# Separate SBUF tiles for the last block's values, with the loads and matmuls of that block moved onto them

A Trainium2 kernel in raw Bass, reviewed for correctness before it was run.

## The reference

~~~python
import numpy as np
import jax
import jax.numpy as jnp
def _softmax(x, axis=-1):
    return jax.nn.softmax(x, axis=axis)
def _gelu(x):
    return jax.nn.gelu(x, approximate=True)
def _silu(x):
    return jax.nn.silu(x)
def _sigmoid(x):
    return jax.nn.sigmoid(x)
def _layernorm(x, axis=-1, eps=1e-05):
    m = jnp.mean(x, axis=axis, keepdims=True)
    v = jnp.var(x, axis=axis, keepdims=True)
    return (x - m) / jnp.sqrt(v + eps)
def _scatter_add(tgt, idx, src, axis=0):
    return tgt.at[idx].add(src)
def _segment_sum(src, seg, n):
    return jax.ops.segment_sum(src, seg, n)
kernel_name = 'mk_rec_standalone_d1_rec_r8_fbc810'
def setup_inputs(seed: int=0):
    np.random.seed(seed)
    _w = jnp.asarray
    def _rec_inputs():
        import jax
        import jax.numpy as jnp
        _rk = jax.random.key(seed)
        r_target_key = -0.00154741 + 1.00114 * jax.random.normal(jax.random.fold_in(_rk, 1), (512, 64), jnp.float32)
        r_item_keys = -0.00010897 + 0.999902 * jax.random.normal(jax.random.fold_in(_rk, 2), (512, 200, 64), jnp.float32)
        r_item_values = 0.000157846 + 1.00013 * jax.random.normal(jax.random.fold_in(_rk, 3), (512, 200, 64), jnp.float32)
        r_mask = jax.random.randint(jax.random.fold_in(_rk, 4), (512, 200), 0, 2, jnp.int32)
        return (r_target_key, r_item_keys, r_item_values, r_mask)
    r_target_key, r_item_keys, r_item_values, r_mask = _rec_inputs()
    def _L0_rec_setup():
        import jax, jax.numpy as jnp
        import numpy as np
        B, L, D = (512, 200, 64)
        key = jax.random.key(seed)
        ks = jax.random.split(key, 7)
        target_key = jax.random.normal(ks[0], (B, D), dtype=jnp.float32)
        item_keys = jax.random.normal(ks[1], (B, L, D), dtype=jnp.float32)
        item_values = jax.random.normal(ks[2], (B, L, D), dtype=jnp.float32)
        mask = jax.random.randint(ks[3], (B, L), 0, 2, dtype=jnp.int32)
        scale = 1.0 / np.sqrt(D)
        W_target = jax.random.uniform(ks[4], (D, D), jnp.float32, -scale, scale)
        W_item = jax.random.uniform(ks[5], (D, D), jnp.float32, -scale, scale)
        W_value = jax.random.uniform(ks[6], (D, D), jnp.float32, -scale, scale)
        return {'target_key': target_key, 'item_keys': item_keys, 'item_values': item_values, 'mask': mask, 'W_target': W_target, 'W_item': W_item, 'W_value': W_value}
    _L0_rec_all = _L0_rec_setup()
    _L0_rec_in = {k: v for k, v in _L0_rec_all.items() if k in ('W_target', 'W_item', 'W_value')}
    del _L0_rec_all
    return {'r_target_key': r_target_key, 'r_item_keys': r_item_keys, 'r_item_values': r_item_values, 'r_mask': r_mask, 'L0_rec_W_target': _L0_rec_in['W_target'], 'L0_rec_W_item': _L0_rec_in['W_item'], 'L0_rec_W_value': _L0_rec_in['W_value']}
def reference(r_target_key, r_item_keys, r_item_values, r_mask, L0_rec_W_target, L0_rec_W_item, L0_rec_W_value):
    import jax
    import jax.numpy as jnp
    def _L0_rec_ref(target_key, item_keys, item_values, mask, W_target, W_item, W_value):
        import jax, jax.numpy as jnp
        import numpy as np
        B, L, D = (512, 200, 64)
        scaler = jnp.float32(D) ** 0.5
        q = target_key @ W_target.T
        k = jnp.einsum('bld,ed->ble', item_keys, W_item)
        v = jnp.einsum('bld,ed->ble', item_values, W_value)
        scores = jnp.einsum('bd,bld->bl', q, k) / scaler
        scores = scores + -100000000.0 * (1.0 - mask.astype(scores.dtype))
        w = jax.nn.softmax(scores, axis=1)
        return jnp.einsum('bl,bld->bd', w, v)
    y = _L0_rec_ref(r_target_key, r_item_keys, r_item_values, r_mask, L0_rec_W_target, L0_rec_W_item, L0_rec_W_value)
    return y
_drawn_inputs = setup_inputs
def setup_inputs(seed=0):
    import zlib
    import numpy as np
    out = dict(_drawn_inputs(seed))
    spreads = {}
    factors = {}
    for name, (base, spread) in spreads.items():
        noise = np.random.default_rng([zlib.crc32(name.encode()), seed]).standard_normal(out[name].shape)
        drawn = base * np.exp(spread * noise) if base else spread * noise
        out[name] = jnp.asarray(drawn.astype(out[name].dtype))
    for name, factor in factors.items():
        out[name] = (out[name] * factor).astype(out[name].dtype)
    return out
~~~

## The kernel before

This version passed the check below.

~~~python
from contextlib import ExitStack
import concourse.bass as bass
from concourse import mybir
ALU = mybir.AluOpType
ACT = mybir.ActivationFunctionType
F32 = mybir.dt.float32
AX_X = mybir.AxisListType.X
P = 128
GRP = 4
GU = P // GRP
NT = 2
QUADS = GU // 4
QUADS_T = QUADS // NT
OCT = 8
OCTS = GU // OCT
OCTS_T = OCTS // NT
PAIRS_T = GU // 2 // NT
FULL = 128
HALF = 64
EIGHTH = 8
REPS = P // EIGHTH
PITCH_Q = GU + 4
PITCH_O = GU + OCT
PITCH_OH = GU + 2 * OCT
PITCH_P = GU + 2
LATE = GU // NT
QUARTER = 32
MASKED = 1.0e8
ROUND = 16
def masked_attention_kernel(nc, first, keys, values_a, values_b, out):
    B, D = out.shape
    L = FULL + HALF + EIGHTH
    NBLK = B // P
    VB = 2 * D
    OB = OCT * D
    QB = 2 * L
    KCOLS = QUADS_T * GRP * QB
    W_TARGET = KCOLS
    W_ITEM = W_TARGET + D
    TARGETS = W_ITEM + D
    W_VALUE = TARGETS + B // 2
    MASK = W_VALUE + D
    FIRST = MASK + NBLK * L
    assert tuple(first.shape) == (P, FIRST)
    assert 2 * D == P and B == 4 * P
    A_HALF = OB
    A_FULL = A_HALF + GRP * OB
    A_COLS = A_FULL + OCTS_T * GRP * OB
    B_FULL = GRP * OB
    B_COLS = B_FULL + OCTS_T * GRP * OB
    CUTS = (0, 5, 7, PAIRS_T)
    out_blocks = out.rearrange("(n u) d -> n u d", u=P)
    with ExitStack() as ctx:
        def sb(name, shape, dt=F32):
            return ctx.enter_context(nc.sbuf_tensor(name, shape, dt))
        def psum(name, shape):
            return ctx.enter_context(nc.psum_tensor(name, shape, F32))
        def sem(name):
            return ctx.enter_context(nc.semaphore(name))
        key_room = sb("key_room", [P, KCOLS + FIRST])
        first_tile = key_room[:, KCOLS:]
        key_slot = (key_room[:, KCOLS:2 * KCOLS], key_room[:, 0:KCOLS])
        w_target = first_tile[:, W_TARGET:W_ITEM]
        w_item = first_tile[:, W_ITEM:TARGETS]
        targets = first_tile[:, TARGETS:W_VALUE]
        w_value_twice = first_tile[:, W_VALUE:MASK]
        mask = first_tile[:, MASK:FIRST].bitcast(mybir.dt.int32)
        value_a = sb("value_a", [P, A_COLS])
        value_b = sb("value_b", [P, B_COLS])
        w_both = sb("w_both", [P, 2 * D])
        mask_bias = sb("mask_bias", [P, NBLK, L])
        ident = sb("ident", [P, P])
        own_octet = sb("own_octet", [P, GRP, NT, OCTS_T, OCT])
        place_in_quad = sb("place_in_quad", [P, 4])
        in_pair = sb("in_pair", [P, 2])
        parity = sb("parity", [P, 2])
        in_octet = sb("in_octet", [P, OCT])
        sta_query = sb("sta_query", [P, GRP, QUADS, PITCH_Q])
        sta_full = sb("sta_full", [P, GRP, OCTS, PITCH_O])
        sta_half = sb("sta_half", [P, GRP, NT, PITCH_OH])
        sta_eighth = sb("sta_eighth", [P, P])
        late_full = sb("late_full", [P, GRP, LATE + PAIRS_T * PITCH_P])
        late_single = sb("late_single", [P, GRP, 2 * GU])
        w_value_other = sb("w_value_other", [P, D])
        second_biased = sb("second_biased", [P, L])
        biased = sb("biased", [P, L])
        neg_max = sb("neg_max", [P, 1])
        expd = sb("expd", [P, L])
        half_twice = sb("half_twice", [P, 2, HALF])
        eighth_again = sb("eighth_again", [P, REPS, EIGHTH])
        exp_sum = sb("exp_sum", [P, NBLK])
        inv_sum = sb("inv_sum", [P, NBLK])
        context_slots = sb("context_slots", [P, OCT, D])
        context = sb("context", [P, D])
        context_even = sb("context_even", [P, D])
        context_rest = sb("context_rest", [P, D])
        turned_rest = sb("turned_rest", [P, D])
        turned_single = sb("turned_single", [P, D])
        context_t = sb("context_t", [D, P])
        result = sb("result", [P, NBLK, D])
        ps_query = [psum(f"ps_query{h}", [P, B // 2]) for h in range(2)]
        ps_scores = psum("ps_scores", [P, 512])
        ps_turn_full = psum("ps_turn_full", [P, 512])
        ps_turn_rest = psum("ps_turn_rest", [P, 512])
        ps_context = psum("ps_context", [P, 512])
        ps_late = psum("ps_late", [P, 512])
        ps_small = psum("ps_small", [P, 512])
        ps_full_t = ps_turn_full[:, 0:P]
        ps_half_t = ps_turn_rest[:, 0:P]
        ps_eighth_t = ps_turn_rest[:, P:2 * P]
        ps_w_both = ps_small[:, 256:256 + 2 * D]
        ps_context_t = ps_small[:, 0:P]
        ps_single = ps_query[0][:, 0:D]
        ps_project = ps_small[:, P:P + D]
        s_key = [sem(f"s_key{s}") for s in range(NT)]
        s_octet_piece = [sem(f"s_octet_piece{k}") for k in range(OCTS_T)]
        s_value = [sem(f"s_value{s}") for s in range(NT)]
        s_value_piece = [sem(f"s_value_piece{c}") for c in range(len(CUTS))]
        s_key_used = sem("s_key_used")
        s_value_used = sem("s_value_used")
        s_fill = sem("s_fill")
        s_ident = sem("s_ident")
        s_own = sem("s_own")
        s_places = sem("s_places")
        s_query_zero = sem("s_query_zero")
        s_full_zero = sem("s_full_zero")
        s_half_zero = sem("s_half_zero")
        s_late_zero = sem("s_late_zero")
        s_both = sem("s_both")
        s_both_copied = sem("s_both_copied")
        s_query = sem("s_query")
        s_sta_query = sem("s_sta_query")
        s_mask_bias = sem("s_mask_bias")
        s_second = sem("s_second")
        s_biased = sem("s_biased")
        s_neg_max = sem("s_neg_max")
        s_exp = sem("s_exp")
        s_half_twice = sem("s_half_twice")
        s_eighth_again = sem("s_eighth_again")
        s_inv_sum = sem("s_inv_sum")
        s_turn_full = sem("s_turn_full")
        s_turn_rest = sem("s_turn_rest")
        s_sta_full = sem("s_sta_full")
        s_sta_rest = sem("s_sta_rest")
        s_late_done = sem("s_late_done")
        s_late_full = sem("s_late_full")
        s_slots = sem("s_slots")
        s_context = sem("s_context")
        s_late_single = sem("s_late_single")
        s_single_done = sem("s_single_done")
        s_other = sem("s_other")
        s_context_even = sem("s_context_even")
        s_context_rest = sem("s_context_rest")
        s_turned_rest = sem("s_turned_rest")
        s_turned_single = sem("s_turned_single")
        s_context_t = sem("s_context_t")
        s_context_t_copied = sem("s_context_t_copied")
        s_project = sem("s_project")
        s_result = sem("s_result")
        s_stored = sem("s_stored")
        block = ctx.enter_context(nc.Block())
        @block.sync
        def _(sp):
            def load_keys(n):
                for s in range(NT):
                    if n > 0:
                        sp.wait_ge(s_key_used, NT * (n - 1) + s + 1)
                    if n == 0 and s == 0:
                        sp.dma_start(first_tile, first).then_inc(s_key[s], 16)
                    else:
                        sp.dma_start(key_slot[s], keys[n * NT + s - 1]).then_inc(s_key[s], 16)
            def load_values_a(n):
                if n > 0:
                    sp.wait_ge(s_value_used, NT * (n - 1) + 1)
                if n < NBLK - 1:
                    sp.dma_start(value_a[:], values_a[n]).then_inc(s_value[0], 16)
                else:
                    for k in range(OCTS_T):
                        begin = A_FULL + k * GRP * OB
                        end = begin + GRP * OB
                        sp.dma_start(value_a[:, begin:end], values_a[n][:, begin:end]).then_inc(s_octet_piece[k], 16)
                    sp.dma_start(value_a[:, 0:A_FULL], values_a[n][:, 0:A_FULL]).then_inc(s_value[0], 16)
            def load_values_b(n):
                if n > 0:
                    sp.wait_ge(s_value_used, NT * n)
                if n < NBLK - 1:
                    sp.dma_start(value_b[:], values_b[n]).then_inc(s_value[1], 16)
                else:
                    begin = 0
                    for c, cut in enumerate(CUTS):
                        end = B_FULL + cut * GRP * VB
                        sp.dma_start(value_b[:, begin:end], values_b[n][:, begin:end]).then_inc(s_value_piece[c], 16)
                        begin = end
            for n in range(NBLK):
                load_keys(n)
                if n > 0:
                    load_values_b(n - 1)
                load_values_a(n)
            load_values_b(NBLK - 1)
        @block.gpsimd
        def _(pool):
            nc.gpsimd.memset(ident[:], 0.0).then_inc(s_fill, 1)
            pool.wait_ge(s_fill, 1)
            nc.gpsimd.affine_select(out=ident[:], in_=ident[:], compare_op=ALU.not_equal, fill=1.0, base=0,
                                    pattern=[[-1, P]], channel_multiplier=1).then_inc(s_ident, 1)
            nc.gpsimd.memset(sta_full[:], 0.0).then_inc(s_full_zero, 1)
            nc.gpsimd.memset(sta_half[:], 0.0).then_inc(s_half_zero, 1)
            nc.gpsimd.memset(own_octet[:], 1.0).then_inc(s_fill, 1)
            pool.wait_ge(s_fill, 2)
            def keep_rows(tile, columns, first_row, done):
                base, pattern = first_row
                nc.gpsimd.affine_select(out=columns, in_=columns, compare_op=ALU.is_ge, fill=0.0, base=-base,
                                        pattern=[[-step, count] for step, count in pattern],
                                        channel_multiplier=1).then_inc(s_fill, 1)
                pool.wait_ge(s_fill, done)
                nc.gpsimd.affine_select(out=columns, in_=columns, compare_op=ALU.is_ge, fill=0.0,
                                        base=base + EIGHTH - 1, pattern=[[step, count] for step, count in pattern],
                                        channel_multiplier=-1).then_inc(s_own, 1)
            octet_rows = [[OCTS_T * EIGHTH, GRP], [EIGHTH, OCTS_T], [0, OCT]]
            keep_rows(own_octet, own_octet[:, :, 0], (0, octet_rows), 3)
            keep_rows(own_octet, own_octet[:, :, 1], (HALF, octet_rows), 4)
            nc.gpsimd.memset(late_full[:], 0.0).then_inc(s_late_zero, 1)
            nc.gpsimd.memset(late_single[:], 0.0).then_inc(s_late_zero, 1)
            for n in range(NBLK):
                pool.wait_ge(s_exp, ROUND * (n + 1))
                if n > 0:
                    pool.wait_ge(s_turn_rest, n)
                nc.gpsimd.tensor_copy(half_twice[:], expd[:, FULL:FULL + HALF].unsqueeze(1).to_broadcast([P, 2, HALF])) \
                    .then_inc(s_half_twice, ROUND)
        @block.scalar
        def _(act):
            act.wait_ge(s_both, 2)
            nc.scalar.mul(w_both[:], ps_w_both, float(D) ** -0.5).then_inc(s_both_copied, 1)
            def place_odd_queries(n):
                if n == 0:
                    act.wait_ge(s_query_zero, 1)
                    act.wait_ge(s_query, 1)
                else:
                    act.wait_ge(s_query, 1)
                    act.wait_ge(s_key_used, NT * n)
                users = ps_query[n // 2][D:P, n % 2 * P:(n % 2 + 1) * P].rearrange("p (g i b e) -> p g i b e", g=GRP, b=2, e=2)
                nc.scalar.copy(sta_query[D:P, :, :, 1:4:2], users[:, :, :, :, 1]).then_inc(s_sta_query, ROUND // 2)
            def exponentials(n):
                act.wait_ge(s_neg_max, n + 1)
                if n > 0:
                    act.wait_ge(s_turn_full, n)
                    act.wait_ge(s_half_twice, ROUND * n)
                    act.wait_ge(s_eighth_again, ROUND * n)
                nc.scalar.activation(expd[:], biased[:], ACT.Exp, bias=neg_max[:, 0:1], scale=1.0,
                                     accum_out=exp_sum[:, n:n + 1]).then_inc(s_exp, ROUND)
            def place_full(n):
                if n == 0:
                    act.wait_ge(s_full_zero, 1)
                act.wait_ge(s_turn_full, n + 1)
                nc.scalar.copy(sta_full[:, :, :, 0:OCT], ps_full_t.rearrange("p (g o x) -> p g o x", g=GRP, x=OCT)) \
                    .then_inc(s_sta_full, ROUND)
            def place_late_full():
                act.wait_ge(s_late_zero, 2)
                nc.scalar.copy(
                    late_full[:, :, LATE:].rearrange("p g (i c) -> p g i c", c=PITCH_P)[:, :, :, 0:2],
                    ps_full_t.rearrange("p (g s i e) -> p g s i e", g=GRP, s=NT, e=2)[:, :, 1]).then_inc(s_late_full, 1)
                nc.scalar.copy(late_single[:, :, GU - 2::GU + 1],
                               ps_full_t.rearrange("p (g u) -> p g u", g=GRP)[:, :, GU - 2:GU]).then_inc(s_late_single, 1)
            def swap_value_weights():
                for q in range(P // QUARTER):
                    source = q + 1 - 2 * (q % 2)
                    nc.scalar.copy(w_value_other[q * QUARTER:(q + 1) * QUARTER, :],
                                   w_value_twice[source * QUARTER:(source + 1) * QUARTER, :]).then_inc(s_other, 1)
            def copy_context_t(n):
                act.wait_ge(s_context_t, n + 1)
                if n > 0:
                    act.wait_ge(s_project, n)
                nc.scalar.copy(context_t[:], ps_context_t[0:D, :]).then_inc(s_context_t_copied, ROUND)
            def finish(n):
                act.wait_ge(s_project, n + 1)
                act.wait_ge(s_inv_sum, n + 1)
                nc.scalar.activation(result[:, n, :], ps_project, ACT.Copy, scale=inv_sum[:, n:n + 1]) \
                    .then_inc(s_result, 1)
                act.wait_ge(s_result, n + 1)
                act.dma_start(out_blocks[n], result[:, n, :]).then_inc(s_stored, 16)
            place_odd_queries(0)
            swap_value_weights()
            for n in range(NBLK):
                exponentials(n)
                if n < NBLK - 1:
                    place_odd_queries(n + 1)
                place_full(n)
                if n == NBLK - 1:
                    place_late_full()
                if n > 0:
                    copy_context_t(n - 1)
                    finish(n - 1)
            finish(NBLK - 1)
            act.wait_ge(s_stored, 16 * NBLK)
        @block.vector
        def _(dve):
            nc.vector.memset(sta_query[:], 0.0).then_inc(s_query_zero, 1)
            dve.wait_ge(s_ident, 1)
            nc.vector.tensor_reduce(place_in_quad[:], ident[:].rearrange("p (q c) -> p c q", c=4), AX_X, ALU.add) \
                .then_inc(s_places, 1)
            nc.vector.tensor_reduce(in_octet[:], ident[:].rearrange("p (o x) -> p x o", x=OCT), AX_X, ALU.add) \
                .then_inc(s_places, 1)
            dve.wait_ge(s_places, 2)
            nc.vector.tensor_reduce(in_pair[:], place_in_quad[:].rearrange("p (b e) -> p b e", e=2), AX_X, ALU.add) \
                .then_inc(s_places, 1)
            nc.vector.tensor_reduce(parity[:], place_in_quad[:].rearrange("p (b e) -> p e b", e=2), AX_X, ALU.add) \
                .then_inc(s_places, 1)
            def place_even_queries(n):
                if n == 0:
                    dve.wait_ge(s_query_zero, 1)
                    dve.wait_ge(s_query, 1)
                else:
                    dve.wait_ge(s_query, 1)
                    dve.wait_ge(s_key_used, NT * n)
                users = ps_query[n // 2][0:D, n % 2 * P:(n % 2 + 1) * P].rearrange("p (g i b e) -> p g i b e", g=GRP, b=2, e=2)
                nc.vector.tensor_copy(sta_query[0:D, :, :, 0:4:2], users[:, :, :, :, 0]).then_inc(s_sta_query, ROUND // 2)
            def shift(n):
                dve.wait_ge(s_key_used, NT * (n + 1))
                if n == 0:
                    dve.wait_ge(s_mask_bias, 1)
                    dve.wait_ge(s_places, 4)
                else:
                    dve.wait_ge(s_exp, ROUND * n)
                nc.vector.scalar_tensor_tensor(second_biased[:], ps_scores[:, L:2 * L], in_pair[:, 1:2],
                                               mask_bias[:, n, :], ALU.mult, ALU.add).then_inc(s_second, 1)
                dve.wait_ge(s_second, n + 1)
                nc.vector.scalar_tensor_tensor(biased[:], ps_scores[:, 0:L], in_pair[:, 0:1],
                                               second_biased[:], ALU.mult, ALU.add).then_inc(s_biased, 1)
                dve.wait_ge(s_biased, n + 1)
                nc.vector.tensor_reduce(neg_max[:], biased[:], AX_X, ALU.max, negate=True).then_inc(s_neg_max, 1)
            def repeat_eighth(n):
                dve.wait_ge(s_exp, ROUND * (n + 1))
                if n > 0:
                    dve.wait_ge(s_turn_rest, n)
                nc.vector.tensor_copy(eighth_again[:],
                                      expd[:, FULL + HALF:L].unsqueeze(1).to_broadcast([P, REPS, EIGHTH])) \
                    .then_inc(s_eighth_again, ROUND)
            def place_rest(n):
                if n == 0:
                    dve.wait_ge(s_half_zero, 1)
                    dve.wait_ge(s_own, 2)
                dve.wait_ge(s_turn_rest, n + 1)
                halves = ps_half_t.rearrange("p (g s o x) -> p g s o x", g=GRP, s=NT, x=OCT)
                nc.vector.tensor_copy(sta_half[0:HALF, :, :, 0:OCT], halves[0:HALF, :, :, 0]) \
                    .then_inc(s_sta_rest, ROUND // 4)
                nc.vector.tensor_copy(sta_half[HALF:P, :, :, OCT:2 * OCT], halves[HALF:P, :, :, 1]) \
                    .then_inc(s_sta_rest, ROUND // 4)
                nc.vector.tensor_tensor(sta_eighth[:], ps_eighth_t, own_octet[:].rearrange("p g s o x -> p (g s o x)"),
                                        ALU.mult).then_inc(s_sta_rest, ROUND // 2)
            def invert_sum(n):
                dve.wait_ge(s_exp, ROUND * (n + 1))
                nc.vector.reciprocal(inv_sum[:, n:n + 1], exp_sum[:, n:n + 1]).then_inc(s_inv_sum, 1)
            def take_context(n):
                dve.wait_ge(s_value_used, NT * (n + 1))
                if n > 0:
                    dve.wait_ge(s_context, ROUND * n)
                    dve.wait_ge(s_context_t, n)
                nc.vector.tensor_tensor(context_slots[:], ps_context[:].rearrange("p (x d) -> p x d", x=OCT),
                                        in_octet[:].unsqueeze(2).to_broadcast([P, OCT, D]), ALU.mult) \
                    .then_inc(s_slots, 1)
                dve.wait_ge(s_slots, n + 1)
                nc.vector.tensor_reduce(context[:], context_slots[:].rearrange("p x d -> p d x"), AX_X, ALU.add) \
                    .then_inc(s_context, ROUND)
            def add_pairs():
                dve.wait_ge(s_context, ROUND * NBLK)
                dve.wait_ge(s_late_done, 1)
                nc.vector.scalar_tensor_tensor(context_even[:], ps_late[:, 0:D], parity[:, 0:1], context[:],
                                               ALU.mult, ALU.add).then_inc(s_context_even, 1)
                dve.wait_ge(s_context_even, 1)
                nc.vector.scalar_tensor_tensor(context_rest[:], ps_late[:, D:2 * D], parity[:, 1:2], context_even[:],
                                               ALU.mult, ALU.add).then_inc(s_context_rest, 1)
            def turn_blocks():
                dve.wait_ge(s_context_rest, 1)
                nc.vector.transpose(turned_rest[:], context_rest[:]).then_inc(s_turned_rest, 1)
                dve.wait_ge(s_single_done, 1)
                nc.vector.transpose(turned_single[:], ps_single).then_inc(s_turned_single, 1)
            place_even_queries(0)
            dve.wait_ge(s_key[0], 16)
            nc.vector.tensor_scalar(mask_bias[:].rearrange("p n l -> p (n l)"), mask, -1.0, MASKED, ALU.add, ALU.mult).then_inc(s_mask_bias, 1)
            for n in range(NBLK):
                shift(n)
                repeat_eighth(n)
                invert_sum(n)
                if n < NBLK - 1:
                    place_even_queries(n + 1)
                if n > 0:
                    take_context(n - 1)
                place_rest(n)
            take_context(NBLK - 1)
            add_pairs()
            turn_blocks()
        @block.tensor
        def _(pe):
            pe.wait_ge(s_key[0], 16)
            for h in range(2):
                rows = slice(h * D, (h + 1) * D)
                nc.tensor.matmul(ps_w_both[rows, :], w_target[rows, :],
                                 w_item[rows, :].unsqueeze(1).to_broadcast([D, 2, D]),
                                 start=True, stop=True).then_inc(s_both, 1)
            pe.wait_ge(s_both_copied, 1)
            for h in range(2):
                rows = slice(h * D, (h + 1) * D)
                last = nc.tensor.matmul(ps_query[h][:], w_both[rows, :], targets[rows, :], start=True, stop=True)
            last.then_inc(s_query, 1)
            def window(sta, g, i):
                return sta[:, g].rearrange("p i c -> p (i c)")[:, i * GU:(i + 1) * GU]
            def score(done):
                for s in range(NT):
                    pe.wait_ge(s_key[s], done)
                    if s == 0:
                        pe.wait_ge(s_sta_query, done)
                    for k in range(QUADS_T):
                        for g in range(GRP):
                            c = (k * GRP + g) * QB
                            last = nc.tensor.matmul(
                                ps_scores[g * GU:(g + 1) * GU, 0:QB], window(sta_query, g, s * QUADS_T + k),
                                key_slot[s][:, c:c + QB], start=s == 0 and k == 0,
                                stop=s == NT - 1 and k == QUADS_T - 1)
                    last.then_inc(s_key_used, 1)
            def turn_weights(done):
                pe.wait_ge(s_exp, done)
                nc.tensor.transpose(ps_full_t, expd[:, 0:FULL], ident[:]).then_inc(s_turn_full, 1)
                pe.wait_ge(s_half_twice, done)
                nc.tensor.transpose(ps_half_t, half_twice[:].rearrange("p r l -> p (r l)"), ident[:])
                pe.wait_ge(s_eighth_again, done)
                nc.tensor.transpose(ps_eighth_t, eighth_again[:].rearrange("p r l -> p (r l)"), ident[:]) \
                    .then_inc(s_turn_rest, 1)
            def weigh_octets(k):
                for g in range(GRP):
                    c = A_FULL + (k * GRP + g) * OB
                    nc.tensor.matmul(ps_context[g * GU:(g + 1) * GU, :], window(sta_full, g, k),
                                     value_a[:, c:c + OB], start=k == 0, stop=False)
            def weigh_a_rest(done):
                pe.wait_ge(s_sta_rest, done)
                nc.tensor.matmul(ps_context[:], sta_eighth[:], value_a[:, 0:OB], start=False, stop=False)
                for g in range(GRP):
                    c = A_HALF + g * OB
                    last = nc.tensor.matmul(ps_context[g * GU:(g + 1) * GU, :], window(sta_half, g, 0),
                                            value_a[:, c:c + OB], start=False, stop=False)
                last.then_inc(s_value_used, 1)
            def weigh_a(done):
                pe.wait_ge(s_value[0], done)
                pe.wait_ge(s_sta_full, done)
                for k in range(OCTS_T):
                    weigh_octets(k)
                weigh_a_rest(done)
            def weigh_octet_pieces():
                pe.wait_ge(s_slots, NBLK - 1)
                pe.wait_ge(s_sta_full, ROUND * NBLK)
                for k in range(OCTS_T):
                    pe.wait_ge(s_octet_piece[k], 16)
                    weigh_octets(k)
            def weigh_b(done):
                pe.wait_ge(s_value[1], done)
                for g in range(GRP):
                    c = g * OB
                    nc.tensor.matmul(ps_context[g * GU:(g + 1) * GU, :], window(sta_half, g, 1),
                                     value_b[:, c:c + OB], start=False, stop=False)
                for k in range(OCTS_T):
                    for g in range(GRP):
                        c = B_FULL + (k * GRP + g) * OB
                        last = nc.tensor.matmul(ps_context[g * GU:(g + 1) * GU, :], window(sta_full, g, OCTS_T + k),
                                                value_b[:, c:c + OB], start=False, stop=k == OCTS_T - 1)
                last.then_inc(s_value_used, 1)
            def turn_context(done):
                pe.wait_ge(s_ident, 1)
                pe.wait_ge(s_context, done)
                nc.tensor.transpose(ps_context_t[0:D, :], context[:], ident[:]).then_inc(s_context_t, 1)
            def project(done):
                pe.wait_ge(s_context_t_copied, done)
                nc.tensor.matmul(ps_project, context_t[:], w_value_twice[0:D, :], start=True, stop=True) \
                    .then_inc(s_project, 1)
            def weigh_late():
                pe.wait_ge(s_value_piece[0], 16)
                for g in range(GRP):
                    c = g * OB
                    last = nc.tensor.matmul(ps_context[g * GU:(g + 1) * GU, :], window(sta_half, g, 1),
                                            value_b[:, c:c + OB], start=False, stop=True)
                last.then_inc(s_value_used, 1)
                pe.wait_ge(s_late_full, 1)
                for k in range(PAIRS_T - 1):
                    if k in CUTS:
                        pe.wait_ge(s_value_piece[CUTS.index(k) + 1], 16)
                    for g in range(GRP):
                        c = B_FULL + (k * GRP + g) * VB
                        last = nc.tensor.matmul(ps_late[g * GU:(g + 1) * GU, 0:VB], late_full[:, g, k * GU:(k + 1) * GU],
                                                value_b[:, c:c + VB], start=k == 0, stop=k == PAIRS_T - 2)
                last.then_inc(s_late_done, 1)
            def weigh_singles():
                pe.wait_ge(s_late_single, 1)
                pe.wait_ge(s_value_piece[len(CUTS) - 1], 16)
                for e in range(2):
                    for g in range(GRP):
                        c = B_FULL + ((PAIRS_T - 1) * GRP + g) * VB + e * D
                        last = nc.tensor.matmul(ps_single[g * GU:(g + 1) * GU, :], late_single[:, g, e * GU:(e + 1) * GU],
                                                value_b[:, c:c + D], start=e == 0, stop=e == 1)
                last.then_inc(s_single_done, 1)
            def project_blocks(turned, start):
                for b in range(D // QUARTER):
                    for q in range(P // QUARTER):
                        rows = slice(q * QUARTER, (q + 1) * QUARTER)
                        weights = w_value_twice if b == q % 2 else w_value_other
                        last = nc.tensor.matmul(ps_project[rows, :], turned[rows, b * QUARTER:(b + 1) * QUARTER],
                                                weights[rows, :], start=start and b == 0,
                                                stop=not start and b == D // QUARTER - 1)
                return last
            def project_last():
                pe.wait_ge(s_result, NBLK - 1)
                pe.wait_ge(s_other, P // QUARTER)
                pe.wait_ge(s_turned_rest, 1)
                project_blocks(turned_rest, True)
                pe.wait_ge(s_turned_single, 1)
                project_blocks(turned_single, False).then_inc(s_project, 1)
            before_register = pe.alloc_register("before")
            pe.reg_mov(before_register, 0)
            with nc.Fori(ROUND, ROUND * (NBLK + 1), ROUND, engines=[mybir.EngineType.PE]) as done:
                before = pe.snap(before_register)
                score(done)
                with pe.If(done > ROUND):
                    weigh_b(before)
                turn_weights(done)
                with pe.If(done < ROUND * NBLK):
                    with pe.If(done > ROUND):
                        turn_context(before)
                        project(before)
                    weigh_a(done)
                pe.reg_add(before_register, before_register, ROUND)
            weigh_octet_pieces()
            turn_context(ROUND * (NBLK - 1))
            project(ROUND * (NBLK - 1))
            pe.wait_ge(s_value[0], 16 * NBLK)
            weigh_a_rest(ROUND * NBLK)
            weigh_late()
            weigh_singles()
            project_last()
def kernel(**inputs):
    import numpy as np
    import concourse.bacc as bacc
    from concourse.bass_utils import run_bass_kernel_spmd
    target, mask = np.asarray(inputs["r_target_key"]), np.asarray(inputs["r_mask"])
    B, L = mask.shape
    D = target.shape[1]
    NBLK = B // P
    tiles = NBLK * NT
    k = np.asarray(inputs["r_item_keys"]).reshape(NBLK, GRP, NT, QUADS_T, 2, 2, L, D)
    k = k.transpose(0, 2, 5, 7, 3, 1, 4, 6).reshape(tiles, P, QUADS_T * GRP * 2 * L)
    v = np.asarray(inputs["r_item_values"]).reshape(NBLK, GRP, NT, OCTS_T, OCT, L, D)
    full = v[..., 0:FULL, :].transpose(0, 2, 5, 3, 1, 4, 6).reshape(NBLK, NT, FULL, OCTS_T * GRP * OCT * D)
    half = v[..., FULL:FULL + HALF, :].transpose(0, 2, 3, 5, 1, 4, 6).reshape(NBLK, NT, P, GRP * OCT * D)
    eighth = v[..., FULL + HALF:L, :].transpose(0, 2, 1, 3, 5, 4, 6).reshape(NBLK, NT, HALF, OCT * D)
    late = v[NBLK - 1, :, 1].reshape(GRP, PAIRS_T, 2, L, D)
    late_full = late[..., 0:FULL, :].transpose(3, 1, 0, 2, 4).reshape(FULL, PAIRS_T * GRP * 2 * D)
    eighth = eighth.reshape(NBLK, P, OCT * D)
    full_b = full[:, 1].copy()
    full_b[NBLK - 1] = late_full
    values_b = np.concatenate([half[:, 1], full_b], axis=2)
    halves = np.split(np.asarray(target).T, 2, axis=1)
    small = np.concatenate([
        np.concatenate([inputs["L0_rec_W_target"], inputs["L0_rec_W_item"], half_targets,
                        np.asarray(inputs["L0_rec_W_value"]).T], axis=1) for half_targets in halves], axis=0)
    mask_rows = np.ascontiguousarray(mask.reshape(NBLK, P, L).transpose(1, 0, 2).reshape(P, NBLK * L))
    small = np.concatenate([small, mask_rows.view(np.float32)], axis=1)
    arrays = {
        "first": np.concatenate([k[0], small], axis=1),
        "keys": k[1:],
        "values_a": np.concatenate([eighth, half[:, 0], full[:, 0]], axis=2),
        "values_b": values_b,
    }
    arrays = {name: np.ascontiguousarray(a) for name, a in arrays.items()}
    nc = bacc.Bacc("TRN2", target_bir_lowering=False, num_devices=1)
    args = [nc.dram_tensor(name, a.shape, mybir.dt.from_np(a.dtype), kind="ExternalInput").ap()
            for name, a in arrays.items()]
    out = nc.dram_tensor("out", target.shape, F32, kind="ExternalOutput").ap()
    masked_attention_kernel(nc, *args, out)
    r = run_bass_kernel_spmd(nc, [arrays], core_ids=[0])
    return r.results[0]["out"]
~~~

## The change

The last block's values get their own tiles, `last_a` and `last_b`, instead of reusing `value_a` and `value_b`. Their loads no longer have to wait until the PE has finished with the previous block's values, so the sync queue can stream them early and the tail of the kernel finds its data already in SBUF. The weighting helpers take the tile as an argument, so the loop reads `value_a` and the tail reads `last_a`. The arithmetic is unchanged.

~~~diff
--- before.py
+++ after.py
@@ -66,8 +66,10 @@
         w_value_twice = first_tile[:, W_VALUE:MASK]
         mask = first_tile[:, MASK:FIRST].bitcast(mybir.dt.int32)
         value_a = sb("value_a", [P, A_COLS])
         value_b = sb("value_b", [P, B_COLS])
+        last_a = sb("last_a", [P, A_COLS])
+        last_b = sb("last_b", [P, B_COLS])
         w_both = sb("w_both", [P, 2 * D])
         mask_bias = sb("mask_bias", [P, NBLK, L])
         ident = sb("ident", [P, P])
         own_octet = sb("own_octet", [P, GRP, NT, OCTS_T, OCT])
@@ -169,28 +171,28 @@
                         sp.dma_start(first_tile, first).then_inc(s_key[s], 16)
                     else:
                         sp.dma_start(key_slot[s], keys[n * NT + s - 1]).then_inc(s_key[s], 16)
             def load_values_a(n):
-                if n > 0:
-                    sp.wait_ge(s_value_used, NT * (n - 1) + 1)
                 if n < NBLK - 1:
+                    if n > 0:
+                        sp.wait_ge(s_value_used, NT * (n - 1) + 1)
                     sp.dma_start(value_a[:], values_a[n]).then_inc(s_value[0], 16)
                 else:
                     for k in range(OCTS_T):
                         begin = A_FULL + k * GRP * OB
                         end = begin + GRP * OB
-                        sp.dma_start(value_a[:, begin:end], values_a[n][:, begin:end]).then_inc(s_octet_piece[k], 16)
-                    sp.dma_start(value_a[:, 0:A_FULL], values_a[n][:, 0:A_FULL]).then_inc(s_value[0], 16)
+                        sp.dma_start(last_a[:, begin:end], values_a[n][:, begin:end]).then_inc(s_octet_piece[k], 16)
+                    sp.dma_start(last_a[:, 0:A_FULL], values_a[n][:, 0:A_FULL]).then_inc(s_value[0], 16)
             def load_values_b(n):
-                if n > 0:
-                    sp.wait_ge(s_value_used, NT * n)
                 if n < NBLK - 1:
+                    if n > 0:
+                        sp.wait_ge(s_value_used, NT * n)
                     sp.dma_start(value_b[:], values_b[n]).then_inc(s_value[1], 16)
                 else:
                     begin = 0
                     for c, cut in enumerate(CUTS):
                         end = B_FULL + cut * GRP * VB
-                        sp.dma_start(value_b[:, begin:end], values_b[n][:, begin:end]).then_inc(s_value_piece[c], 16)
+                        sp.dma_start(last_b[:, begin:end], values_b[n][:, begin:end]).then_inc(s_value_piece[c], 16)
                         begin = end
             for n in range(NBLK):
                 load_keys(n)
                 if n > 0:
@@ -424,33 +426,33 @@
                 nc.tensor.transpose(ps_half_t, half_twice[:].rearrange("p r l -> p (r l)"), ident[:])
                 pe.wait_ge(s_eighth_again, done)
                 nc.tensor.transpose(ps_eighth_t, eighth_again[:].rearrange("p r l -> p (r l)"), ident[:]) \
                     .then_inc(s_turn_rest, 1)
-            def weigh_octets(k):
+            def weigh_octets(tile, k):
                 for g in range(GRP):
                     c = A_FULL + (k * GRP + g) * OB
                     nc.tensor.matmul(ps_context[g * GU:(g + 1) * GU, :], window(sta_full, g, k),
-                                     value_a[:, c:c + OB], start=k == 0, stop=False)
-            def weigh_a_rest(done):
+                                     tile[:, c:c + OB], start=k == 0, stop=False)
+            def weigh_a_rest(tile, done):
                 pe.wait_ge(s_sta_rest, done)
-                nc.tensor.matmul(ps_context[:], sta_eighth[:], value_a[:, 0:OB], start=False, stop=False)
+                nc.tensor.matmul(ps_context[:], sta_eighth[:], tile[:, 0:OB], start=False, stop=False)
                 for g in range(GRP):
                     c = A_HALF + g * OB
                     last = nc.tensor.matmul(ps_context[g * GU:(g + 1) * GU, :], window(sta_half, g, 0),
-                                            value_a[:, c:c + OB], start=False, stop=False)
+                                            tile[:, c:c + OB], start=False, stop=False)
                 last.then_inc(s_value_used, 1)
             def weigh_a(done):
                 pe.wait_ge(s_value[0], done)
                 pe.wait_ge(s_sta_full, done)
                 for k in range(OCTS_T):
-                    weigh_octets(k)
-                weigh_a_rest(done)
+                    weigh_octets(value_a, k)
+                weigh_a_rest(value_a, done)
             def weigh_octet_pieces():
                 pe.wait_ge(s_slots, NBLK - 1)
                 pe.wait_ge(s_sta_full, ROUND * NBLK)
                 for k in range(OCTS_T):
                     pe.wait_ge(s_octet_piece[k], 16)
-                    weigh_octets(k)
+                    weigh_octets(last_a, k)
             def weigh_b(done):
                 pe.wait_ge(s_value[1], done)
                 for g in range(GRP):
                     c = g * OB
@@ -474,27 +476,27 @@
                 pe.wait_ge(s_value_piece[0], 16)
                 for g in range(GRP):
                     c = g * OB
                     last = nc.tensor.matmul(ps_context[g * GU:(g + 1) * GU, :], window(sta_half, g, 1),
-                                            value_b[:, c:c + OB], start=False, stop=True)
+                                            last_b[:, c:c + OB], start=False, stop=True)
                 last.then_inc(s_value_used, 1)
                 pe.wait_ge(s_late_full, 1)
                 for k in range(PAIRS_T - 1):
                     if k in CUTS:
                         pe.wait_ge(s_value_piece[CUTS.index(k) + 1], 16)
                     for g in range(GRP):
                         c = B_FULL + (k * GRP + g) * VB
                         last = nc.tensor.matmul(ps_late[g * GU:(g + 1) * GU, 0:VB], late_full[:, g, k * GU:(k + 1) * GU],
-                                                value_b[:, c:c + VB], start=k == 0, stop=k == PAIRS_T - 2)
+                                                last_b[:, c:c + VB], start=k == 0, stop=k == PAIRS_T - 2)
                 last.then_inc(s_late_done, 1)
             def weigh_singles():
                 pe.wait_ge(s_late_single, 1)
                 pe.wait_ge(s_value_piece[len(CUTS) - 1], 16)
                 for e in range(2):
                     for g in range(GRP):
                         c = B_FULL + ((PAIRS_T - 1) * GRP + g) * VB + e * D
                         last = nc.tensor.matmul(ps_single[g * GU:(g + 1) * GU, :], late_single[:, g, e * GU:(e + 1) * GU],
-                                                value_b[:, c:c + D], start=e == 0, stop=e == 1)
+                                                last_b[:, c:c + D], start=e == 0, stop=e == 1)
                 last.then_inc(s_single_done, 1)
             def project_blocks(turned, start):
                 for b in range(D // QUARTER):
                     for q in range(P // QUARTER):
@@ -528,9 +530,9 @@
             weigh_octet_pieces()
             turn_context(ROUND * (NBLK - 1))
             project(ROUND * (NBLK - 1))
             pe.wait_ge(s_value[0], 16 * NBLK)
-            weigh_a_rest(ROUND * NBLK)
+            weigh_a_rest(last_a, ROUND * NBLK)
             weigh_late()
             weigh_singles()
             project_last()
 def kernel(**inputs):
~~~

## The check

The check is the build for the chip, then a run in the instruction-level simulator with its race detector on. The run must end, and the outputs must be finite and agree with the reference within bounds. The ways it can end:

A. it passes
B. a data race: two accesses to the same memory (SBUF, PSUM or DRAM) that nothing orders, a PSUM bank conflict among them
C. a semaphore race: a wait that different increments can meet, or an increment or clear that is not ordered with a wait and can change what the wait sees
D. deadlock or hang: instructions wait on each other for ever, whether the build finds the cycle, the simulator stops, or the run times out
E. NaN or inf turns up in an output or on the way
F. wrong values: finite, but they differ from the reference by more than the check allows
G. a read of memory that was never written or still holds another tile's data, or an access out of bounds
H. the build refuses the kernel: no space, an operand or instruction that the hardware rules do not allow, or a check of the builder such as low-precision accumulation
I. the chip stops the program with an error

## The review, before the run

**Space.** `A_COLS` is 6656 and `B_COLS` is 6144, so the two new tiles add 12800 fp32 columns. All SBUF tensors now come to about 46,700 columns, or 182 KiB per partition. The Trainium skill's SBUF page gives about 208 KiB usable on trn2, so the build should find room.

**Coverage of the new tiles.** The two octet pieces fill `last_a[:, 2560:6656]`, and the closing DMA fills `0:2560`. The four `CUTS` pieces end at 2048, 4608, 5632 and 6144, which covers `last_b`. Every tail read uses the new tiles: `weigh_octets(last_a, k)`, `weigh_a_rest(last_a, ...)`, `weigh_late` and `weigh_singles`. No uninitialised or stale read was found.

**Reuse of `value_a` and `value_b`.** Loads 1 and 2 keep their waits on `s_value_used`. Blocks 0 to 2 still read these tiles, and nothing overwrites them afterwards. `last_a` and `last_b` are written once, so dropping their write-after-read waits is right as far as bytes go.

**Piece semaphores.** Each of `s_octet_piece[k]` and `s_value_piece[c]` has one DMA and one threshold of 16. `s_value[1]` is incremented only by loads 0 to 2, each gated by `s_value_used >= NT * n`. These are safe.

**`s_value_used`.** The PE still raises it eight times. `take_context` waits for 2, 4, 6 and 8, as before.

**`s_value[0]`, the least trusted place.** Four DMAs add 16 each: three loads of `value_a`, then `sp.dma_start(last_a[:, 0:A_FULL], ...).then_inc(s_value[0], 16)`. The PE waits for 16, 32 and 48 in `weigh_a(done)`, and for 64 before `weigh_a_rest(last_a, ...)`.

In the old version, load 3 waited for `s_value_used >= 5`. The fifth increment ends block 2's `weigh_a`, which had itself waited for `s_value[0] >= 48`. That wait therefore also kept load 3's increments away from the 48 threshold.

The sync queue's waits between load 2 and load 3 are now these:
- `load_keys(3)` waits for `s_key_used >= 5` and then `>= 6`, meaning block 2's scores are done.
- `load_values_b(2)` waits for `s_value_used >= 4`, meaning `weigh_b` of block 1 is done.

In the PE's trip with `done == 48` the order is `score`, `weigh_b(before)`, `turn_weights`, `turn_context`, `project`, `weigh_a(done)`. Both conditions are met before `pe.wait_ge(s_value[0], done)` is reached. Neither depends on load 2 of `value_a` having landed.

Load 2 (32 to 48) and the closing `last_a` load can thus be in flight together on one semaphore. `s_value[0] >= 48` can be met by some of load 2's engine completions plus some of the later load's, for example 15 and 1. `weigh_a(48)` could then read part of `value_a` before it lands.

Sharing the SP queue does not order them. The Trainium skill's DMA page states that up to 16 engines finish independently, and that two in-flight DMAs sharing a semaphore can satisfy a wait early. The value_b load and two octet pieces queued between them make the bad timing unlikely, but they provide no happens-before edge.

The final wait for 64 is sound because it needs all four loads. `s_stored` also shares a semaphore among several DMAs, but its only wait is for the full total of 64.

**Deadlock.** The change only removes waits and loses no increments, so no new cycle is possible.

**Numerics and PSUM.** Operand shapes, start and stop flags, and PSUM banks are unchanged. If the simulated timing is benign, the values match.

The race detector should object to the threshold 48 on `s_value[0]`. It could instead report the consequence, `value_a` written by load 2 and read by the PE. A pass would require it to treat one queue's DMAs as completing in order.

A 0.11, B 0.06, C 0.78, D 0.01, E 0.01, F 0.01, G 0.01, H 0.01, I 0.00

Forecast: C

## The result

The version failed with a semaphore race.

~~~text
SemaphoreRace: PE (I-397) waits for semaphore $104 s_value0 >= 48, which can be met by SP (I-69) (incremented it to 48) and also by SP (I-78) (incremented it to 64): on hardware the wait may pass after either.
~~~

## The repair

A later version passed the same check. Against the failing version:

~~~diff
--- before.py
+++ after.py
@@ -115,7 +115,7 @@
         ps_single = ps_query[0][:, 0:D]
         ps_project = ps_small[:, P:P + D]
         s_key = [sem(f"s_key{s}") for s in range(NT)]
-        s_octet_piece = [sem(f"s_octet_piece{k}") for k in range(OCTS_T)]
+        s_last_a = [sem(f"s_last_a{k}") for k in range(OCTS_T + 1)]
         s_value = [sem(f"s_value{s}") for s in range(NT)]
         s_value_piece = [sem(f"s_value_piece{c}") for c in range(len(CUTS))]
         s_key_used = sem("s_key_used")
@@ -180,8 +180,8 @@
                     for k in range(OCTS_T):
                         begin = A_FULL + k * GRP * OB
                         end = begin + GRP * OB
-                        sp.dma_start(last_a[:, begin:end], values_a[n][:, begin:end]).then_inc(s_octet_piece[k], 16)
-                    sp.dma_start(last_a[:, 0:A_FULL], values_a[n][:, 0:A_FULL]).then_inc(s_value[0], 16)
+                        sp.dma_start(last_a[:, begin:end], values_a[n][:, begin:end]).then_inc(s_last_a[k], 16)
+                    sp.dma_start(last_a[:, 0:A_FULL], values_a[n][:, 0:A_FULL]).then_inc(s_last_a[OCTS_T], 16)
             def load_values_b(n):
                 if n < NBLK - 1:
                     if n > 0:
@@ -450,7 +450,7 @@
                 pe.wait_ge(s_slots, NBLK - 1)
                 pe.wait_ge(s_sta_full, ROUND * NBLK)
                 for k in range(OCTS_T):
-                    pe.wait_ge(s_octet_piece[k], 16)
+                    pe.wait_ge(s_last_a[k], 16)
                     weigh_octets(last_a, k)
             def weigh_b(done):
                 pe.wait_ge(s_value[1], done)
@@ -530,7 +530,7 @@
             weigh_octet_pieces()
             turn_context(ROUND * (NBLK - 1))
             project(ROUND * (NBLK - 1))
-            pe.wait_ge(s_value[0], 16 * NBLK)
+            pe.wait_ge(s_last_a[OCTS_T], 16)
             weigh_a_rest(last_a, ROUND * NBLK)
             weigh_late()
             weigh_singles()
~~~

## Which parts matter

Each of these was run through the same check:

- the repair without its part at lines 533 to 533 (from `pe.wait_ge(s_value[0], 16 * NBLK)`) of the failing version: deadlocked ("DeadlockException: Deadlock detected! / simulate(): machine quiescent with 5 timeline(s) still parked — deadlock: /   core 0 I-186: parked on SemWait { wait: SyncWait { sync_type: semaphore, id: 150, ant_name: Some("s_project"), wait_mode: sem_ge_imm, wait_value: Some(4), wait_reg: None }, receive_overhead_ns: 4 }")

## Why

**The fault.** One semaphore, `s_value[0]`, counts four DMAs. Three are `sp.dma_start(value_a[:], values_a[n]).then_inc(s_value[0], 16)` for blocks 0 to 2. The fourth is `sp.dma_start(last_a[:, 0:A_FULL], values_a[n][:, 0:A_FULL]).then_inc(s_value[0], 16)`. The PE waits inside the loop with `pe.wait_ge(s_value[0], done)` for 16, 32 and 48, and after the loop for 64.

The increment to 48 in the message is the third load. The increment to 64 is the closing piece of the last block.

Before the change, `load_values_a(3)` began with a wait for `s_value_used >= NT * 2 + 1 = 5`. The fifth increment comes at the end of block 2's `weigh_a`, which starts with the wait for 48. So the increment to 64 could not begin until the 48 wait had passed. The wait that protected the bytes of `value_a` also ordered the semaphore.

The change moves that wait into the branch `n < NBLK - 1`. The new tiles have no earlier reader, so no bytes are endangered by the write, but the semaphore ordering goes with it.

The SP waits left between the two DMAs are `s_key_used >= 5`, `s_key_used >= 6` and `s_value_used >= 4`. In the trip with `done == 48`, `score` and `weigh_b(before)` satisfy all three before the PE reaches `weigh_a(done)`. Nothing then keeps the fourth DMA's increments behind the 48 wait, which is what the tool reports.

**The repair.** Two lines carry the cure, together with the extra list entry that makes room for them. The closing DMA now uses `.then_inc(s_last_a[OCTS_T], 16)`, and the tail waits with `pe.wait_ge(s_last_a[OCTS_T], 16)`. `s_value[0]` is left with three loads.

Load 1 is issued after `s_value_used >= 1` and load 2 after `>= 3`. Those come after the PE has passed 16 and 32, so each threshold has one possible source. This restores a true order between data and wait; it does not merely quiet the checker. The early loads remain.

Renaming `s_octet_piece` to `s_last_a`, and the renamed wait in `weigh_octet_pieces`, have no part in it: those semaphores already had one DMA each.

**The run without the tail part.** `s_value[0]` then stops at 48. In the PE's code `pe.wait_ge(s_value[0], 16 * NBLK)` stands before `project_last()`, which gives the fourth `s_project` increment; two come from the loop and one from the `project` after it. The PE therefore waits for a 64 that never comes.

The printed line shows a waiter on `s_project >= 4`. The only such wait in the code is the scalar engine's `finish(NBLK - 1)`, so the scalar engine waits for the PE. Moving an increment means moving its wait as well. This run did not report the 48 race before it hung.

**Not settled.** Whether the failing version's values would have matched is not shown. Restoring only the wait for `s_value_used >= 5` before the closing `last_a` load should also restore the order, at the cost of delaying that piece and the `last_b` pieces queued behind it on the sync engine; not run. The other four parked timelines are not named.

## On a chip

It could do harm on a chip. The Trainium skill's DMA page says each of up to 16 DMA engines posts its own +1, and that two DMAs in flight on one semaphore can satisfy a wait before the first has fully landed, which it reports as observed on trn2. Block 2's `weigh_a` could then read part of `value_a` still holding block 1's values; how often this kernel's timing would allow it is not run.

## The review in hindsight

The review named the cause and the letter, including the threshold 48 and the two DMAs involved.

The deciding step was asking what the removed wait had ordered besides bytes: "That wait therefore also kept load 3's increments away from the 48 threshold." It then listed the SP waits that remained and placed each against the PE's order in the `done == 48` trip. That showed none of them came after the 48 wait.

It also rightly separated the 64 wait, which needs all four loads, from the 48 wait, which does not.

One small gap: it names "The value_b load and two octet pieces queued between them" and leaves out the two key loads issued by `load_keys(3)` in the same stretch. They add distance but no order, since the PE waits for them only in the next trip, so the conclusion stands.

## What to carry to other kernels

When a buffer is given its own copy and a reuse wait is dropped, check what else that wait ordered, above all the increments of any semaphore the old and new DMAs share. Move the matching wait together with the increment, or the old total is never reached and the program hangs.
